# A change to a kernel

A Trainium2 kernel in raw Bass. Each change is traced through the code before it is run; then its result is given, and at the end why.

## The inputs

From the reference program:

~~~python
kernel_name = 'mk_rec_standalone_d1_rec_r8_401c7f'
~~~

The reference program's inputs, by name, type and shape:

~~~text
r_numerical_input: float32 [2048, 13]
r_categorical_inputs: int32 [2048, 26]
L0_rec_emb_tables: float32 [26, 12500, 128]
L0_rec_bw0: float32 [512, 13]
L0_rec_bb0: float32 [512]
L0_rec_bw1: float32 [256, 512]
L0_rec_bb1: float32 [256]
L0_rec_bw2: float32 [128, 256]
L0_rec_bb2: float32 [128]
L0_rec_tw0: float32 [1024, 480]
L0_rec_tb0: float32 [1024]
L0_rec_tw1: float32 [1024, 1024]
L0_rec_tb1: float32 [1024]
L0_rec_tw2: float32 [512, 1024]
L0_rec_tb2: float32 [512]
L0_rec_tw3: float32 [256, 512]
L0_rec_tb3: float32 [256]
L0_rec_tw4: float32 [1, 256]
L0_rec_tb4: float32 [1]
~~~

## The kernel

This version passes the check below.

~~~python
from contextlib import ExitStack
import concourse.bass as bass
from concourse import mybir
ALU = mybir.AluOpType
ACT = mybir.ActivationFunctionType
F32 = mybir.dt.float32
F32R = mybir.dt.float32r
I32 = mybir.dt.int32
P = 128
BATCH = 2048
TILE = 512
TILES = BATCH // TILE
SEG_UNITS = [2] * 8
SEGS = len(SEG_UNITS)
LOOP = (0, 6)
UNITS = BATCH // P
FIRST_UNIT = [sum(SEG_UNITS[:s]) for s in range(SEGS)]
WIDE = [P * n for n in SEG_UNITS]
BASE = [P * n for n in FIRST_UNIT]
TABLES = 26
VOCAB = 12500
D = 128
ITEMS = TABLES + 1
ITEM_PITCH = 32
PAIRS = ITEMS * (ITEMS - 1) // 2
TOP_IN = D + PAIRS + 1
DENSE = 13
S = 4
GRAM_M = (S - 1) * ITEM_PITCH + ITEMS
COLS = ITEMS - 1
GRAM_N = S * ITEM_PITCH
CHUNK = 4
CHUNKS = -(-TABLES // CHUNK)
WIDTH = [min(CHUNK, TABLES - CHUNK * k) for k in range(CHUNKS)]
GROUPS = 4
GRAMS = P // (S * GROUPS)
FWDS = -(-ITEMS // CHUNK)
PAIR_TILES = 3
PAIR_ROWS = [P, P, PAIRS + 1 - 2 * P]
BOT_SIZES = [512, 256, 128]
BOT_BLOCKS = 7
NB = TILES * BOT_BLOCKS
BOT_SPLIT = 6
L0, L1, L2, L3, L4 = 0, 8, 16, 20, 22
BLOCKS = 24
STREAM = 12
RAW_HEAD = 10
RAWC = 1024
def pair_at(n):
    return sum(ITEMS - 1 - i for i in range(n + 1, COLS))
def fwd_columns(f):
    top = ITEMS - CHUNK * f
    return range(max(0, top - CHUNK), top)
def unit_segment(U):
    return max(s for s in range(SEGS) if FIRST_UNIT[s] <= U)
def top_blocks(seg):
    return BLOCKS if WIDE[seg] == TILE else BLOCKS - 1
def front_steps(seg):
    steps = []
    for U in range(FIRST_UNIT[seg], FIRST_UNIT[seg] + SEG_UNITS[seg]):
        steps += [("chunk", U, k) for k in range(CHUNKS)] + gram_steps(U)
    return steps[AHEAD if seg > 0 else 0:]
def ahead_steps(seg):
    return [("chunk", FIRST_UNIT[seg], k) for k in range(AHEAD)] if seg < SEGS else []
def gram_steps(U):
    return [("gram", U, h) for h in range(GRAMS)]
def fwd_steps(seg, a, b):
    return [("fwd", seg, f) for f in range(a, b)]
def back_steps(seg, a, b):
    return [("back", seg, k) for k in range(a, b)]
def halves(blocks):
    return [x for b in blocks for x in ([("part", *b[1:]), b] if L1 <= b[2] < L3 else [b])]
def weave(blocks, front, lead):
    slots = halves(blocks)
    steps, put = front[:lead], lead
    for i, b in enumerate(slots):
        steps.append(b)
        upto = lead + round((len(front) - lead) * (i + 1) / len(slots))
        steps += front[put:upto]
        put = upto
    return steps
def head_schedule():
    bottoms = [("bottom", 0, b) for b in range(4)]
    for t in range(TILES + 1):
        for b in ((t + 1, 0), (t + 1, 1), (t, 4), (t + 1, 2), (t + 1, 3), (t, 5), (t - 1, 6)):
            if 0 <= b[0] < TILES:
                bottoms.append(("bottom", *b))
    at = {("bottom", 0, 3): [("raw", 3), ("pads",)], ("bottom", 0, 4): [("raw", 4)]}
    rest = [("raw", r) for r in range(5, RAW_HEAD)]
    for r, b in zip(rest, HEAD_RAW):
        at.setdefault(bottoms[b], []).append(r)
    front = front_steps(0)
    steps = [("raw", r) for r in range(3)]
    for i, b in enumerate(bottoms):
        steps.append(b)
        steps += at.get(b, [])
        for _ in range(HEAD_FRONT.count(i)):
            steps.append(front.pop(0))
    steps += front + [("split", 0, 0), ("split", 0, 1)]
    return steps + fwd_steps(0, 0, FWDS) + back_steps(0, 0, PAIR_TILES) + [("x0", 0)] + ahead_steps(1)
HEAD_FRONT = [3, 5, 8, 11, 14, 16, 18, 20, 21, 22, 23, 23, 24, 24, 25, 25, 26, 26, 27]
HEAD_RAW = [8, 10, 13, 16, 19]
def segment_schedule(seg):
    b = [("block", seg, b) for b in range(top_blocks(seg))]
    n = seg + 1
    if n == SEGS:
        return with_splits(halves(b), seg, None)
    steps = weave(b[:18], front_steps(n), LEAD)
    steps += halves(b[18:19])[:1] + fwd_steps(n, 0, 1) + b[18:19] + fwd_steps(n, 1, 3)
    steps += halves(b[19:20])[:1] + fwd_steps(n, 3, 5) + b[19:20] + fwd_steps(n, 5, 7) + b[20:21]
    steps += back_steps(n, 0, 2) + b[21:22] + back_steps(n, 2, 3) + [("x0", n)] + ahead_steps(n + 1) + b[22:]
    return with_splits(steps, seg, n)
AHEAD = 2
LEAD = 1
def with_splits(steps, seg, nxt):
    out, due = [], []
    for st in steps:
        if st[0] in ("part", "block"):
            out += due
            due = []
        out.append(st)
        if st[0] == "block" and L1 <= st[2] < L3:
            k = st[2] - L1 + 2
            if k < STREAM:
                due = [("split", seg, k)]
            elif nxt:
                due = [("split", nxt, k - STREAM)]
    return out + due
SCHEDULE = [head_schedule()] + [segment_schedule(s) for s in range(SEGS)]
def emptied_by(step):
    return "A" if step[0] == "fwd" else "B"
def number_steps():
    tp_at, tp_a, tp_d, blk_at, split_at = {}, {}, {}, {}, {}
    a = d = 0
    for st in (st for part in SCHEDULE for st in part):
        if st[0] in ("chunk", "fwd", "back"):
            tp_at[st] = len(tp_at) + 1
            a += 1
            d += emptied_by(st) == "B"
            tp_a[tp_at[st]], tp_d[tp_at[st]] = a, d
        elif st[0] in ("bottom", "block"):
            blk_at[st] = len(blk_at) + 1
            if st[2] < (BOT_SPLIT if st[0] == "bottom" else L4):
                split_at[st] = len(split_at) + 1
    return tp_at, tp_a, tp_d, blk_at, split_at
TP_AT, TP_A, TP_D, BLK_AT, SPLIT_AT = number_steps()
_a, _b = ("fwd", LOOP[0] + 1, 0), ("fwd", LOOP[0] + 2, 0)
PER_TP = TP_AT[_b] - TP_AT[_a]
PER_A = TP_A[TP_AT[_b]] - TP_A[TP_AT[_a]]
PER_D = TP_D[TP_AT[_b]] - TP_D[TP_AT[_a]]
PER_UNITS = SEG_UNITS[LOOP[0]]
PER_BLK = top_blocks(LOOP[0])
PER_WIDE = WIDE[LOOP[0]]
PER_SPLIT = L4
PER_GP = GRAMS * PER_UNITS
assert not any(n % 2 for n in (PER_TP, PER_UNITS, PER_SPLIT, PER_GP, STREAM))
def raw_number(seg, k):
    return RAW_HEAD + STREAM * seg + k + 1
def dlrm(nc, idx, xt, bw0, bw1, bw2, bias, w4, b4, wt0, wt3, wstream, tables, y):
    with ExitStack() as ctx:
        def sb(name, shape, dt):
            return ctx.enter_context(nc.sbuf_tensor(name, shape, dt))
        def sem(name):
            return ctx.enter_context(nc.semaphore(name))
        W0 = sb("W0", [P, 2, 4, 1024], F32R)
        W3 = sb("W3", [P, 2, RAWC], F32R)
        W4 = sb("W4", [P, 2, 2], F32R)
        Wring = sb("Wring", [P, 2, 2, RAWC], F32R)
        raw = sb("raw", [P, 2, RAWC], F32)
        w4raw = sb("w4raw", [P, 2], F32)
        A = sb("A", [P, 16, TILE], F32R)
        B = sb("B", [P, 16, TILE], F32R)
        staged = sb("staged", [P, 2, TILE], F32)
        bottom_out = sb("bottom_out", [P, BATCH], F32)
        biases = sb("biases", [P, 29], F32)
        bias4 = sb("bias4", [1, 1], F32)
        G = sb("G", [P, TABLES * D], F32)
        E = sb("E", [P, 2, P, ITEM_PITCH], F32R)
        X = sb("X", [P, ITEMS, P], F32)
        Z = sb("Z", [P, S, PAIRS + 1], F32)
        ident = sb("ident", [P, P], F32)
        idx_all = sb("idx_all", [P, UNITS * TABLES], I32)
        idx_unit = sb("idx_unit", [P, 2, TABLES], I32)
        tp = ctx.enter_context(nc.psum_tensor("tp", [P, 2, 512], F32))
        gp = ctx.enter_context(nc.psum_tensor("gp", [P, 2, GROUPS, 2, GRAM_N], F32))
        mp = ctx.enter_context(nc.psum_tensor("mp", [P, 2, 512], F32))
        R = X[:, :, 0:S * ITEMS].rearrange("q n (s m) -> q n s m", s=S)
        XS = B[:, 8:12, :].rearrange("p a b -> p (a b)")
        BW0 = B[:, 12, :]
        idx_landed = sem("idx_landed")
        small_landed = sem("small_landed")
        raw_landed = [sem(f"raw_landed{i}") for i in range(2)]
        table_offsets = sem("table_offsets")
        consts = sem("consts")
        pads = sem("pads")
        idx_step = sem("idx_step")
        idx_ready = sem("idx_ready")
        idx_copied = sem("idx_copied")
        gather_turn = sem("gather_turn")
        bank_turn = sem("bank_turn")
        gathered = [sem(f"gathered{k}") for k in range(CHUNKS)]
        w_hi, w_lo, w4_ready = sem("w_hi"), sem("w_lo"), sem("w4_ready")
        w4_hi = sem("w4_hi")
        tp_done, tp_act, tp_dve = sem("tp_done"), sem("tp_act"), sem("tp_dve")
        item0_hi, item0_lo = sem("item0_hi"), sem("item0_lo")
        pairs_added = sem("pairs_added")
        gp_done, gp_act, gp_dve = sem("gp_done"), sem("gp_act"), sem("gp_dve")
        x0_hi, x0_lo = sem("x0_hi"), sem("x0_lo")
        block_done = sem("block_done")
        block_emptied, h_hi, h_lo = sem("block_emptied"), sem("h_hi"), sem("h_lo")
        y_stored = sem("y_stored")
        block = ctx.enter_context(nc.Block())
        def run(engine, step):
            for part in SCHEDULE[:LOOP[0] + 1]:
                for kind, *a in part:
                    step(None, kind, *a)
            with engine.Fori(0, LOOP[1] - LOOP[0]) as it:
                for kind, *a in SCHEDULE[LOOP[0] + 1]:
                    step(it, kind, *a)
            for part in SCHEDULE[LOOP[1] + 1:]:
                for kind, *a in part:
                    step(None, kind, *a)
        def at(it, n, per):
            return n if it is None else n + it * per
        @block.sync
        def _(sp):
            sp.dma_start(idx_all[:], idx).then_inc(idx_landed, 16)
            loads = [(raw[0:96, 0, 0:512], bw0), (raw[0:96, 1, :], xt[0]),
                     (raw[:, 0, :], bw1), (raw[:, 1, 0:256], bw2), (raw[0:96, 0, :], xt[1])]
            loads += [(raw[:, (5 + k) % 2, :], wt0[:, k, :]) for k in range(4)]
            loads += [(raw[:, 1, :], wt3)]
            for r, (dst, src) in enumerate(loads):
                if r >= 2:
                    sp.wait_ge(w_lo, r - 1)
                sp.dma_start(dst, src).then_inc(raw_landed[r % 2], 16)
                if r == 1:
                    sp.dma_start(biases[:], bias).then_inc(small_landed, 16)
                    sp.dma_start(w4raw[:], w4).then_inc(small_landed, 16)
                    sp.dma_start(bias4[:], b4).then_inc(small_landed, 16)
            for k in range(2):
                sp.wait_ge(w_lo, raw_number(0, k) - 2)
                sp.dma_start(raw[:, k, :], wstream[k]).then_inc(raw_landed[k], 16)
            def reload(seg, k):
                sp.wait_ge(w_lo, seg * STREAM + raw_number(0, k))
                sp.dma_start(raw[:, k % 2, :], wstream[(k + 2) % STREAM]).then_inc(raw_landed[k % 2], 16)
            with sp.Fori(0, SEGS - 1) as seg:
                for k in range(STREAM):
                    reload(seg, k)
            for k in range(STREAM - 2):
                reload(SEGS - 1, k)
            sp.wait_ge(block_emptied, len(BLK_AT))
            sp.dma_start(y, bottom_out[0:1, :]).then_inc(y_stored, 16)
            sp.wait_ge(y_stored, 16)
        @block.gpsimd
        def _(pool):
            offs = X[:, 0:4, :].rearrange("p a b -> p (a b)").bitcast(I32)[:, 0:UNITS * TABLES]
            pool.iota(offs.rearrange("p (a t) -> p a t", t=TABLES), pattern=[[0, UNITS], [VOCAB, TABLES]],
                      base=0, channel_multiplier=0).then_inc(table_offsets, 1)
            pool.memset(ident[:], 0.0).then_inc(consts, 1)
            pool.wait_ge(consts, 1)
            pool.affine_select(out=ident[:], in_=ident[:], compare_op=ALU.not_equal, fill=1.0, base=0,
                               pattern=[[-1, P]], channel_multiplier=1).then_inc(consts, 1)
            pool.wait_ge(idx_ready, 1)
            def copy_indices(U, par):
                pool.tensor_copy(idx_unit[:, par, :], idx_all[:, bass.ds(U * TABLES, TABLES)]).then_inc(idx_copied, 1)
                pool.wait_ge(idx_copied, U + 1)
                pool.sem_inc(gather_turn, 1)
            def gather_unit(U, it=None):
                for k in range(CHUNKS):
                    if U > 0:
                        pool.wait_ge(tp_done, at(it, TP_AT["chunk", U - 1, k], PER_TP))
                    if k == 0:
                        copy_indices(at(it, U, PER_UNITS), U % 2)
                    else:
                        pool.sem_inc(gather_turn, 1)
                    for i in range(WIDTH[k]):
                        t = CHUNK * k + i
                        pool.indirect_dma_start(G[:, t * D:(t + 1) * D], None, tables,
                                                bass.IndirectOffsetOnAxis(idx_unit[:, U % 2, t:t + 1], 0)
                                                ).then_inc(gathered[k], 16)
            first = FIRST_UNIT[LOOP[0] + 1] + 1
            turns = min(LOOP[1] - LOOP[0], (UNITS - first) // PER_UNITS)
            for U in range(first):
                gather_unit(U)
            with pool.Fori(0, turns) as it:
                for U in range(first, first + PER_UNITS):
                    gather_unit(U, it)
            for U in range(first + PER_UNITS * turns, UNITS):
                gather_unit(U)
        def segment_out(seg, it):
            return bottom_out[:, bass.ds(at(it, BASE[seg], PER_WIDE), WIDE[seg])]
        def mp_bank(st):
            return (BLK_AT[st] - 1 if st[0] == "bottom" else st[2]) % 2
        def item0_source(U, it):
            seg = unit_segment(U)
            src = segment_out(seg, it).rearrange("d (s j g) -> d j g s", s=S, j=SEG_UNITS[seg])
            return src[:, U - FIRST_UNIT[seg]]
        def item0_views(U, it):
            return (*(E[:, h, :, 0].rearrange("d (g s) -> d g s", s=S) for h in range(2)), item0_source(U, it))
        def gram_views(s, U, h):
            rows = ITEM_PITCH if s < S - 1 else ITEMS
            q = P // S * (U - FIRST_UNIT[unit_segment(U)]) + GROUPS * h
            at_s = slice(s * ITEM_PITCH, s * ITEM_PITCH + ITEMS)
            u, v = (gp[32 * s:32 * s + rows, h % 2, :, i, at_s] for i in range(2))
            return X[32 * s:32 * s + rows, :, q:q + GROUPS].rearrange("p n i -> p i n"), u, v
        def tp_bank(st):
            return (TP_AT[st] - 1) % 2
        def chunk_views(U, k):
            hi, lo = (E[:, h, :, 1 + CHUNK * k:1 + CHUNK * k + WIDTH[k]].rearrange("d p i -> d i p") for h in range(2))
            src = tp[:, tp_bank(("chunk", U, k)), 0:WIDTH[k] * P]
            return hi, lo, src.rearrange("d (i p) -> d i p", i=WIDTH[k])
        def out_tiles(b):
            if b < L1:
                return A[:, b], A[:, 8 + b], 7 + b
            if b < L2:
                return B[:, b - L1], B[:, 8 + b - L1], 7 + b
            if b < L3:
                return A[:, b - L2], A[:, 4 + b - L2], 7 + b
            return B[:, 8 + b - L3], B[:, 10 + b - L3], 7 + b
        def bottom_tiles(t, b):
            if b < 4:
                return A[:, 8 * (t % 2) + b], A[:, 8 * (t % 2) + 4 + b], b
            return B[:, 4 * (t % 2) + b - 4], B[:, 4 * (t % 2) + b - 2], b
        def raw_parts(r):
            if r == 0:
                return raw[0:96, 0, 0:512], BW0[0:96], BW0, (32, 64)
            if r in (1, 4):
                half = XS[:, RAWC * (r // 4):RAWC * (r // 4 + 1)]
                return raw[0:96, r % 2, :], half[0:96], half, (64, 96)
            if r == 2:
                return raw[:, 0, :], Wring[:, 0, 0, :], Wring[:, 0, 1, :], (0, P)
            if r == 3:
                return raw[:, 1, 0:256], Wring[:, 1, 0, 0:256], Wring[:, 1, 1, 0:256], (0, P)
            if r < 9:
                return raw[:, r % 2, :], W0[:, 0, r - 5], W0[:, 1, r - 5], (0, P)
            return raw[:, 1, :], W3[:, 0], W3[:, 1], (0, P)
        def slot_used(seg, k):
            if seg == 0 and k < 2:
                return NB
            return BLK_AT["block", seg, L1 + k - 2] if k >= 2 else BLK_AT["block", seg - 1, L3 + k - 2]
        @block.scalar
        def _(act):
            def empty_split(it, st, col, w):
                n, ns = BLK_AT[st], SPLIT_AT[st]
                if ns > 2:
                    act.wait_ge(h_lo, at(it, ns - 2, PER_SPLIT))
                act.wait_ge(block_done, at(it, n, PER_BLK))
                act.activation(staged[:, (ns - 1) % 2, 0:w], mp[:, mp_bank(st), 0:w], ACT.Relu,
                               bias=biases[:, col:col + 1]).then_inc(block_emptied, 1)
            def step(it, kind, *a):
                st = (kind, *a)
                if kind == "raw":
                    r, = a
                    act.wait_ge(raw_landed[r % 2], 16 * (r // 2 + 1))
                    src, hi, _, _ = raw_parts(r)
                    act.activation(hi, src, ACT.Copy).then_inc(w_hi, 1)
                    if r == 3:
                        act.activation(W4[:, 0], w4raw[:], ACT.Copy).then_inc(w4_hi, 1)
                elif kind == "split":
                    seg, k = a
                    act.wait_ge(raw_landed[k % 2], at(it, 16 * ((raw_number(seg, k) - 1) // 2 + 1), 16 * STREAM // 2))
                    act.wait_ge(block_done, at(it, slot_used(seg, k), PER_BLK))
                    act.activation(Wring[:, k % 2, 0], raw[:, k % 2], ACT.Copy).then_inc(w_hi, 1)
                elif kind == "bottom":
                    t, b = a
                    if b < BOT_SPLIT:
                        empty_split(None, st, bottom_tiles(t, b)[2], TILE)
                    else:
                        act.wait_ge(block_done, BLK_AT[st])
                        act.activation(bottom_out[:, t * TILE:(t + 1) * TILE], mp[:, mp_bank(st), :], ACT.Relu,
                                       bias=biases[:, 6:7]).then_inc(block_emptied, 1)
                elif kind == "block":
                    seg, b = a
                    if b < L4:
                        empty_split(it, st, out_tiles(b)[2], WIDE[seg])
                    else:
                        act.wait_ge(block_done, at(it, BLK_AT[st], PER_BLK))
                        act.activation(bottom_out[0:1, bass.ds(at(it, BASE[seg] + (b - L4) * 256, PER_WIDE), 256)],
                                       mp[0:1, mp_bank(st), 0:256], ACT.Identity, bias=bias4[:]
                                       ).then_inc(block_emptied, 1)
                elif kind == "chunk":
                    U, k = a
                    if k == 0 and U > 0:
                        act.wait_ge(gp_done, at(it, GRAMS * U, PER_GP))
                    if k == CHUNKS - 1:
                        tile = BASE[unit_segment(U)] // TILE
                        act.wait_ge(block_emptied, BLK_AT["bottom", tile if it is None else TILES - 1, 6])
                        hi, _, src = item0_views(U, it)
                        act.activation(hi, src, ACT.Copy).then_inc(item0_hi, 1)
                    act.wait_ge(tp_done, at(it, TP_AT[st], PER_TP))
                    hi, _, src = chunk_views(U, k)
                    act.activation(hi, src, ACT.Copy).then_inc(tp_act, 1)
                elif kind == "gram":
                    U, h = a
                    seg = unit_segment(U)
                    if seg > 0 and U == FIRST_UNIT[seg] and h == 0:
                        act.wait_ge(pairs_added, at(it, FWDS * seg, FWDS))
                    act.wait_ge(gp_done, at(it, GRAMS * U + h + 1, PER_GP))
                    for s in range(S):
                        dst, u, _ = gram_views(s, U, h)
                        last = act.activation(dst, u, ACT.Copy, scale=0.5)
                    last.then_inc(gp_act, 1)
                elif kind == "fwd":
                    seg, f = a
                    act.wait_ge(tp_done, at(it, TP_AT[st], PER_TP))
                    rows, cols = WIDE[seg] // S, fwd_columns(f)
                    src = tp[0:rows, tp_bank(st), 0:len(cols) * P].rearrange("q (n s m) -> q n s m", s=S, m=ITEM_PITCH)
                    act.activation(R[0:rows, cols[0]:cols[-1] + 1], src[:, :, :, 0:ITEMS], ACT.Copy).then_inc(tp_act, 1)
                elif kind == "back":
                    seg, k = a
                    act.wait_ge(tp_done, at(it, TP_AT[st], PER_TP))
                    act.activation(B[0:PAIR_ROWS[k], 1 + k, 0:WIDE[seg]], tp[0:PAIR_ROWS[k], tp_bank(st), 0:WIDE[seg]],
                                   ACT.Copy).then_inc(tp_act, 1)
                elif kind == "x0":
                    seg, = a
                    act.activation(B[:, 0, 0:WIDE[seg]], segment_out(seg, it), ACT.Copy).then_inc(x0_hi, 1)
            act.wait_ge(small_landed, 48)
            run(act, step)
        @block.vector
        def _(dve):
            def minus_hi(dst, full, hi):
                return dve.tensor_tensor(dst, full, hi.bitcast(F32), ALU.subtract)
            def split_output(it, st, hi, lo, w):
                n = SPLIT_AT[st]
                whole = staged[:, (n - 1) % 2, 0:w]
                dve.wait_ge(block_emptied, at(it, BLK_AT[st], PER_BLK))
                dve.tensor_copy(hi[:, 0:w], whole).then_inc(h_hi, 1)
                dve.wait_ge(h_hi, at(it, n, PER_SPLIT))
                minus_hi(lo[:, 0:w], whole, hi[:, 0:w]).then_inc(h_lo, 1)
            def step(it, kind, *a):
                st = (kind, *a)
                if kind == "raw":
                    r, = a
                    dve.wait_ge(w_hi, r + 1)
                    src, hi, lo, (p0, p1) = raw_parts(r)
                    minus_hi(lo[p0:p1], src[p0:p1], hi[p0:p1]).then_inc(w_lo, 1)
                    if r == 3:
                        dve.wait_ge(w4_hi, 1)
                        minus_hi(W4[:, 1], w4raw[:], W4[:, 0]).then_inc(w4_ready, 1)
                elif kind == "pads":
                    dve.memset(E[:, :, :, ITEMS:ITEM_PITCH].bitcast(F32), 0.0).then_inc(pads, 1)
                    dve.memset(Z[:, :, PAIRS:PAIRS + 1], 0.0).then_inc(pads, 1)
                elif kind == "split":
                    seg, k = a
                    dve.wait_ge(w_hi, at(it, raw_number(seg, k), STREAM))
                    minus_hi(Wring[:, k % 2, 1], raw[:, k % 2], Wring[:, k % 2, 0]).then_inc(w_lo, 1)
                elif kind == "bottom":
                    t, b = a
                    if b < BOT_SPLIT:
                        hi, lo, _ = bottom_tiles(t, b)
                        split_output(None, st, hi, lo, TILE)
                elif kind == "block":
                    seg, b = a
                    if b < L4:
                        hi, lo, _ = out_tiles(b)
                        split_output(it, st, hi, lo, WIDE[seg])
                elif kind == "chunk":
                    U, k = a
                    if k == CHUNKS - 1:
                        dve.wait_ge(item0_hi, at(it, U + 1, PER_UNITS))
                        hi, lo, src = item0_views(U, it)
                        minus_hi(lo, src, hi).then_inc(item0_lo, 1)
                    dve.wait_ge(tp_act, at(it, TP_A[TP_AT[st]], PER_A))
                    hi, lo, src = chunk_views(U, k)
                    minus_hi(lo, src, hi).then_inc(tp_dve, 1)
                elif kind == "gram":
                    U, h = a
                    dve.wait_ge(gp_act, at(it, GRAMS * U + h + 1, PER_GP))
                    for s in range(S):
                        dst, _, v = gram_views(s, U, h)
                        last = dve.tensor_tensor(dst, v, dst, ALU.add)
                    last.then_inc(gp_dve, 1)
                elif kind == "fwd":
                    seg, f = a
                    dve.wait_ge(tp_act, at(it, TP_A[TP_AT[st]], PER_A))
                    rows = WIDE[seg] // S
                    for n in fwd_columns(f):
                        if n < COLS:
                            last = dve.tensor_tensor(Z[0:rows, :, pair_at(n):pair_at(n) + COLS - n],
                                                     R[0:rows, n, :, n + 1:ITEMS],
                                                     R[0:rows, n + 1:ITEMS, :, n].rearrange("q m s -> q s m"), ALU.add)
                    last.then_inc(pairs_added, 1)
                elif kind == "back":
                    seg, k = a
                    dve.wait_ge(tp_act, at(it, TP_A[TP_AT[st]], PER_A))
                    minus_hi(B[0:PAIR_ROWS[k], 5 + k, 0:WIDE[seg]], tp[0:PAIR_ROWS[k], tp_bank(st), 0:WIDE[seg]],
                             B[0:PAIR_ROWS[k], 1 + k, 0:WIDE[seg]]).then_inc(tp_dve, 1)
                elif kind == "x0":
                    seg, = a
                    dve.wait_ge(x0_hi, at(it, seg + 1, 1))
                    minus_hi(B[:, 4, 0:WIDE[seg]], segment_out(seg, it), B[:, 0, 0:WIDE[seg]]).then_inc(x0_lo, 1)
            n_idx = UNITS * TABLES
            scratch = X[:].rearrange("p a b -> p (a b)")
            offs = scratch[:, 0:n_idx].bitcast(I32)
            wrap, clamped = scratch[:, 512:512 + n_idx], scratch[:, 1024:1024 + n_idx]
            dve.wait_ge(idx_landed, 16)
            dve.tensor_scalar(wrap, idx_all[:], 0.0, float(VOCAB), ALU.is_lt, ALU.mult).then_inc(idx_step, 1)
            dve.wait_ge(idx_step, 1)
            dve.tensor_tensor(clamped, wrap, idx_all[:], ALU.add).then_inc(idx_step, 1)
            dve.wait_ge(idx_step, 2)
            dve.tensor_scalar(clamped, clamped, 0.0, float(VOCAB - 1), ALU.max, ALU.min).then_inc(idx_step, 1)
            dve.wait_ge(idx_step, 3)
            dve.wait_ge(table_offsets, 1)
            dve.tensor_tensor(idx_all[:], clamped, offs, ALU.add).then_inc(idx_ready, 1)
            dve.wait_ge(small_landed, 48)
            run(dve, step)
        @block.tensor
        def _(pe):
            def products(st, k_tiles, width=TILE, half=None):
                out = mp[:, mp_bank(st), 0:width]
                last_k = len(k_tiles) - 1
                for k, (whi, wlo, xhi, xlo, wait) in enumerate(k_tiles):
                    if half is not None and k * 2 // len(k_tiles) != half:
                        continue
                    if wait:
                        pe.wait_ge(*wait)
                    o = out[0:whi.shape[1]]
                    pe.matmul(o, whi, xhi, start=(k == 0), stop=False)
                    pe.matmul(o, whi, xlo, start=False, stop=False)
                    last = pe.matmul(o, wlo, xhi, start=False, stop=(k == last_k))
                if half != 0:
                    last.then_inc(block_done, 1)
            def wait_for_bank(it, st):
                last = TP_AT[st] - 2
                if last < 1:
                    return
                if next(emptied_by(x) for x, n in TP_AT.items() if n == last) == "A":
                    pe.wait_ge(tp_act, at(it, TP_A[last], PER_A))
                else:
                    pe.wait_ge(tp_dve, at(it, TP_D[last], PER_D))
                if st[0] != "chunk":
                    pe.sem_inc(bank_turn, 1)
            def step(it, kind, *a):
                st = (kind, *a)
                halved = kind == "part" or kind == "block" and L1 <= a[1] < L3
                if kind in ("bottom", "block") and BLK_AT[st] > 2 and not halved:
                    back = 1 if kind == "block" and a[1] == 0 and top_blocks(max(a[0] - 1, 0)) % 2 else 2
                    pe.wait_ge(block_emptied, at(it, BLK_AT[st] - back, PER_BLK))
                if kind == "bottom":
                    t, b = a
                    if b < 4:
                        pe.wait_ge(w_lo, 2 if t < 2 else 5)
                        pe.matmul(mp[:, mp_bank(st), :], BW0[0:96, b * P:(b + 1) * P],
                                  XS[0:96, t * TILE:(t + 1) * TILE], start=True, stop=True).then_inc(block_done, 1)
                    elif b < 6:
                        m = b - 4
                        pe.wait_ge(w_lo, 3)
                        products(st, [(Wring[:, 0, 0, k * 256 + m * P:k * 256 + (m + 1) * P],
                                       Wring[:, 0, 1, k * 256 + m * P:k * 256 + (m + 1) * P],
                                       *bottom_tiles(t, k)[:2], (h_lo, SPLIT_AT["bottom", t, k])) for k in range(4)])
                    else:
                        pe.wait_ge(w_lo, 4)
                        products(st, [(Wring[:, 1, 0, k * P:(k + 1) * P], Wring[:, 1, 1, k * P:(k + 1) * P],
                                       *bottom_tiles(t, 4 + k)[:2], (h_lo, SPLIT_AT["bottom", t, 4 + k]))
                                      for k in range(2)])
                elif kind in ("part", "block"):
                    seg, b = a
                    w = WIDE[seg]
                    def ready(first, k):
                        return (h_lo, at(it, SPLIT_AT["block", seg, first + k], PER_SPLIT))
                    if b < L1:
                        if b == 0:
                            pe.wait_ge(w_lo, RAW_HEAD)
                            pe.wait_ge(x0_lo, at(it, seg + 1, 1))
                            pe.wait_ge(tp_dve, at(it, TP_D[TP_AT["back", seg, PAIR_TILES - 1]], PER_D))
                        rows = [P] + PAIR_ROWS
                        products(st, [(W0[0:rows[k], 0, k, b * P:(b + 1) * P], W0[0:rows[k], 1, k, b * P:(b + 1) * P],
                                       B[0:rows[k], k, 0:w], B[0:rows[k], 4 + k, 0:w], None) for k in range(4)], w)
                    elif b < L3:
                        q, blk = b - L1, ("block", seg, b)
                        if kind == "part":
                            pe.wait_ge(block_emptied, at(it, BLK_AT[blk] - 2, PER_BLK))
                            pe.wait_ge(w_lo, at(it, raw_number(seg, q), STREAM))
                        src, first = (A, L0) if b < L2 else (B, L1)
                        start = b in (L1, L2)
                        products(blk, [(Wring[:, q % 2, 0, k * P:(k + 1) * P], Wring[:, q % 2, 1, k * P:(k + 1) * P],
                                        src[:, k, 0:w], src[:, 8 + k, 0:w], ready(first, k) if start else None)
                                       for k in range(8)], w, half=0 if kind == "part" else 1)
                    elif b < L4:
                        m = b - L3
                        products(st, [(W3[:, 0, k * 256 + m * P:k * 256 + (m + 1) * P],
                                       W3[:, 1, k * 256 + m * P:k * 256 + (m + 1) * P],
                                       A[:, k, 0:w], A[:, 4 + k, 0:w], ready(L2, k) if m == 0 else None)
                                      for k in range(4)], w)
                    else:
                        if seg == 0:
                            pe.wait_ge(w4_ready, 1)
                        c = slice((b - L4) * 256, (b - L4 + 1) * 256)
                        products(st, [(W4[:, 0, k:k + 1], W4[:, 1, k:k + 1], B[:, 8 + k, c], B[:, 10 + k, c],
                                       ready(L3, k) if b == L4 else None) for k in range(2)], 256)
                elif kind == "chunk":
                    U, k = a
                    pe.wait_ge(gathered[k], at(it, 16 * WIDTH[k] * (U + 1), 16 * WIDTH[k] * PER_UNITS))
                    wait_for_bank(it, st)
                    for i in range(WIDTH[k]):
                        t = CHUNK * k + i
                        last = pe.transpose(tp[:, tp_bank(st), i * P:(i + 1) * P], G[:, t * D:(t + 1) * D], ident[:])
                    last.then_inc(tp_done, 1)
                elif kind == "gram":
                    U, h = a
                    if U == 0 and h == 0:
                        pe.wait_ge(pads, 2)
                        pe.wait_ge(idx_ready, 1)
                    if h == 0:
                        pe.wait_ge(tp_dve, at(it, TP_D[TP_AT["chunk", U, CHUNKS - 1]], PER_D))
                        pe.wait_ge(item0_lo, at(it, U + 1, PER_UNITS))
                    if GRAMS * U + h >= 2:
                        pe.wait_ge(gp_dve, at(it, GRAMS * U + h - 1, PER_GP))
                    for i in range(GROUPS):
                        p = S * (GROUPS * h + i)
                        last = pe.matmul(gp[0:GRAM_M, h % 2, i].rearrange("p h n -> p (h n)"),
                                         E[:, 0, p:p + S, :].rearrange("d s m -> d (s m)")[:, 0:GRAM_M],
                                         E[:, :, p:p + S, :].rearrange("d h s m -> d h (s m)"),
                                         start=True, stop=True)
                    last.then_inc(gp_done, 1)
                elif kind == "fwd":
                    seg, f = a
                    if f == 0:
                        pe.wait_ge(gp_dve, at(it, GRAMS * (FIRST_UNIT[seg] + SEG_UNITS[seg]), PER_GP))
                    wait_for_bank(it, st)
                    rows = WIDE[seg] // S
                    for i, n in enumerate(fwd_columns(f)):
                        last = pe.transpose(tp[0:rows, tp_bank(st), i * P:i * P + GRAM_M], X[0:GRAM_M, n, 0:rows],
                                            ident[0:GRAM_M, 0:GRAM_M])
                    last.then_inc(tp_done, 1)
                elif kind == "back":
                    seg, k = a
                    f = max(f for f in range(FWDS) for n in fwd_columns(f) if n < COLS and pair_at(n) < P * (k + 1))
                    pe.wait_ge(pairs_added, at(it, FWDS * seg + f + 1, FWDS))
                    wait_for_bank(it, st)
                    rows = WIDE[seg] // S
                    for s in range(S):
                        last = pe.transpose(tp[0:PAIR_ROWS[k], tp_bank(st), s * rows:(s + 1) * rows],
                                            Z[0:rows, s, k * P:k * P + PAIR_ROWS[k]], ident[0:rows, 0:rows])
                    last.then_inc(tp_done, 1)
            pe.wait_ge(consts, 2)
            run(pe, step)
def kernel(**inputs):
    import numpy as np
    import concourse.bacc as bacc
    from concourse import mybir as mb
    from concourse.bass_utils import run_bass_kernel_spmd
    v = {k.replace("L0_rec_", ""): np.asarray(a) for k, a in inputs.items()}
    idx = [v["r_categorical_inputs"][b:b + w].reshape(S, n, P // S, TABLES).transpose(2, 0, 1, 3).reshape(P, -1)
           for b, w, n in zip(BASE, WIDE, SEG_UNITS)]
    xt3 = np.zeros((96, BATCH), np.float32)
    bw03 = np.zeros((96, BOT_SIZES[0]), np.float32)
    for q in range(3):
        xt3[32 * q:32 * q + DENSE] = v["r_numerical_input"].T
        bw03[32 * q:32 * q + DENSE] = v["bw0"].T
    def k_major(w):
        out, k = w.shape
        return w.T.reshape(k // P, P, out).transpose(1, 0, 2)
    def m_blocks(w):
        out, k = w.shape
        return w.reshape(out // P, P, k // P, P).transpose(0, 3, 2, 1).reshape(out // P, P, k)
    order = [D + m * (m - 1) // 2 + n for n in reversed(range(COLS)) for m in range(n + 1, ITEMS)]
    cols = list(range(D)) + order + [TOP_IN - 1]
    w0 = np.zeros((1024, 4 * P), np.float32)
    w0[:, :TOP_IN] = v["tw0"][:, cols]
    bias = np.concatenate([v[n].reshape(-1, P) for n in ("bb0", "bb1", "bb2", "tb0", "tb1", "tb2", "tb3")]).T
    arrays = {
        "idx": np.concatenate(idx, axis=1),
        "xt": np.stack([xt3[:, :RAWC], xt3[:, RAWC:]]),
        "bw0": bw03,
        "bw1": k_major(v["bw1"]).reshape(P, -1),
        "bw2": k_major(v["bw2"]).reshape(P, -1),
        "bias": bias,
        "w4": v["tw4"].reshape(2, P).T,
        "b4": v["tb4"].reshape(1, 1),
        "wt0": k_major(w0),
        "wt3": k_major(v["tw3"]).reshape(P, -1),
        "wstream": np.concatenate([m_blocks(v["tw1"]), m_blocks(v["tw2"])]),
        "tables": v["emb_tables"].reshape(TABLES * VOCAB, D),
    }
    arrays = {k: np.ascontiguousarray(a) for k, a in arrays.items()}
    nc = bacc.Bacc("TRN2", target_bir_lowering=False, num_devices=1)
    t = {k: nc.dram_tensor(k, a.shape, mb.dt.from_np(a.dtype), kind="ExternalInput").ap() for k, a in arrays.items()}
    y = nc.dram_tensor("y", (1, BATCH), mb.dt.from_np(np.dtype("float32")), kind="ExternalOutput").ap()
    dlrm(nc, t["idx"], t["xt"], t["bw0"], t["bw1"], t["bw2"], t["bias"], t["w4"], t["b4"], t["wt0"], t["wt3"],
         t["wstream"], t["tables"], y)
    r = run_bass_kernel_spmd(nc, [arrays], core_ids=[0])
    return r.results[0]["y"].reshape(BATCH, 1)
~~~

## The check

Each version is built for the chip and then run in the instruction-level simulator with its race detector on. The run must end, and the outputs must be finite and agree with the reference within bounds. A version can fail by a data race, a semaphore race, a deadlock, NaN or inf, wrong values, a read of memory that it has not written, or a refusal by the build. The simulator fills memory that was never written with NaN and refuses most reads of bytes that still belong to an earlier tile.

## Change 1, to the kernel above

~~~diff
--- before.py
+++ after.py
@@ -55,10 +55,11 @@
     return max(s for s in range(SEGS) if FIRST_UNIT[s] <= U)
 def top_blocks(seg):
     return BLOCKS if WIDE[seg] == TILE else BLOCKS - 1
+PAUSE = ("pause",)
 def front_steps(seg):
     steps = []
     for U in range(FIRST_UNIT[seg], FIRST_UNIT[seg] + SEG_UNITS[seg]):
-        steps += [("chunk", U, k) for k in range(CHUNKS)] + gram_steps(U)
+        steps += [("chunk", U, k) for k in range(CHUNKS)] + [PAUSE] + gram_steps(U)
     return steps[AHEAD if seg > 0 else 0:]
 def ahead_steps(seg):
     return [("chunk", FIRST_UNIT[seg], k) for k in range(AHEAD)] if seg < SEGS else []
@@ -78,7 +79,7 @@
         upto = lead + round((len(front) - lead) * (i + 1) / len(slots))
         steps += front[put:upto]
         put = upto
-    return steps
+    return [st for st in steps if st != PAUSE]
 def head_schedule():
     bottoms = [("bottom", 0, b) for b in range(4)]
     for t in range(TILES + 1):
@@ -87,17 +88,17 @@
                 bottoms.append(("bottom", *b))
     at = {("bottom", 0, 3): [("raw", 3), ("pads",)], ("bottom", 0, 4): [("raw", 4)]}
     rest = [("raw", r) for r in range(5, RAW_HEAD)]
-    for r, b in zip(rest, HEAD_RAW):
-        at.setdefault(bottoms[b], []).append(r)
-    front = front_steps(0)
+    for r, i in zip(rest, HEAD_RAW):
+        at.setdefault(bottoms[i], []).append(r)
+    front = [st for st in front_steps(0) if st != PAUSE]
     steps = [("raw", r) for r in range(3)]
     for i, b in enumerate(bottoms):
         steps.append(b)
         steps += at.get(b, [])
         for _ in range(HEAD_FRONT.count(i)):
             steps.append(front.pop(0))
-    steps += front + [("split", 0, 0), ("split", 0, 1)]
-    return steps + fwd_steps(0, 0, FWDS) + back_steps(0, 0, PAIR_TILES) + [("x0", 0)] + ahead_steps(1)
+    steps += front + fwd_steps(0, 0, FWDS) + [("x0", 0)] + back_steps(0, 0, 2) + ahead_steps(1) + back_steps(0, 2, 3)
+    return steps + [("split", 0, 0), ("split", 0, 1)]
 HEAD_FRONT = [3, 5, 8, 11, 14, 16, 18, 20, 21, 22, 23, 23, 24, 24, 25, 25, 26, 26, 27]
 HEAD_RAW = [8, 10, 13, 16, 19]
 def segment_schedule(seg):
@@ -106,12 +107,12 @@
     if n == SEGS:
         return with_splits(halves(b), seg, None)
     steps = weave(b[:18], front_steps(n), LEAD)
-    steps += halves(b[18:19])[:1] + fwd_steps(n, 0, 1) + b[18:19] + fwd_steps(n, 1, 3)
-    steps += halves(b[19:20])[:1] + fwd_steps(n, 3, 5) + b[19:20] + fwd_steps(n, 5, 7) + b[20:21]
-    steps += back_steps(n, 0, 2) + b[21:22] + back_steps(n, 2, 3) + [("x0", n)] + ahead_steps(n + 1) + b[22:]
+    steps += halves(b[18:19]) + fwd_steps(n, 0, 2)
+    steps += halves(b[19:20])[:1] + fwd_steps(n, 2, 5) + b[19:20] + fwd_steps(n, 5, 7) + b[20:21]
+    steps += [("x0", n)] + back_steps(n, 0, 1) + b[21:22] + back_steps(n, 1, 2) + ahead_steps(n + 1) + b[22:] + back_steps(n, 2, 3)
     return with_splits(steps, seg, n)
-AHEAD = 2
-LEAD = 1
+AHEAD = 1
+LEAD = 0
 def with_splits(steps, seg, nxt):
     out, due = [], []
     for st in steps:
@@ -123,9 +124,7 @@
             k = st[2] - L1 + 2
             if k < STREAM:
                 due = [("split", seg, k)]
-            elif nxt:
-                due = [("split", nxt, k - STREAM)]
-    return out + due
+    return out + ([("split", nxt, 0), ("split", nxt, 1)] if nxt else [])
 SCHEDULE = [head_schedule()] + [segment_schedule(s) for s in range(SEGS)]
 def emptied_by(step):
     return "A" if step[0] == "fwd" else "B"
@@ -290,7 +289,9 @@
         def segment_out(seg, it):
             return bottom_out[:, bass.ds(at(it, BASE[seg], PER_WIDE), WIDE[seg])]
         def mp_bank(st):
-            return (BLK_AT[st] - 1 if st[0] == "bottom" else st[2]) % 2
+            if st[0] == "bottom":
+                return (BLK_AT[st] - 1) % 2
+            return 1 if st[2] == top_blocks(st[1]) - 1 else st[2] % 2
         def item0_source(U, it):
             seg = unit_segment(U)
             src = segment_out(seg, it).rearrange("d (s j g) -> d j g s", s=S, j=SEG_UNITS[seg])
@@ -534,7 +535,7 @@
                 st = (kind, *a)
                 halved = kind == "part" or kind == "block" and L1 <= a[1] < L3
                 if kind in ("bottom", "block") and BLK_AT[st] > 2 and not halved:
-                    back = 1 if kind == "block" and a[1] == 0 and top_blocks(max(a[0] - 1, 0)) % 2 else 2
+                    back = 1 if kind == "block" and a[1] == top_blocks(a[0]) - 1 and a[1] % 2 == 0 else 2
                     pe.wait_ge(block_emptied, at(it, BLK_AT[st] - back, PER_BLK))
                 if kind == "bottom":
                     t, b = a
@@ -561,11 +562,12 @@
                     if b < L1:
                         if b == 0:
                             pe.wait_ge(w_lo, RAW_HEAD)
-                            pe.wait_ge(x0_lo, at(it, seg + 1, 1))
-                            pe.wait_ge(tp_dve, at(it, TP_D[TP_AT["back", seg, PAIR_TILES - 1]], PER_D))
+                        x_ready = [(x0_lo, at(it, seg + 1, 1))]
+                        x_ready += [(tp_dve, at(it, TP_D[TP_AT["back", seg, k]], PER_D)) for k in range(PAIR_TILES)]
                         rows = [P] + PAIR_ROWS
                         products(st, [(W0[0:rows[k], 0, k, b * P:(b + 1) * P], W0[0:rows[k], 1, k, b * P:(b + 1) * P],
-                                       B[0:rows[k], k, 0:w], B[0:rows[k], 4 + k, 0:w], None) for k in range(4)], w)
+                                       B[0:rows[k], k, 0:w], B[0:rows[k], 4 + k, 0:w], x_ready[k] if b == 0 else None)
+                                      for k in range(4)], w)
                     elif b < L3:
                         q, blk = b - L1, ("block", seg, b)
                         if kind == "part":
~~~

### Trace

1. Hunks in order.
 - `PAUSE` enters `front_steps` between a unit's chunks and grams; `weave` and `head_schedule` filter it out.
 - Head tail: fwd, x0(0), back 0-1, chunk(2,0), back 2, then splits (0,0) and (0,1) (B[0..7], tp, Wring).
 - Segment tail: block 18 unsplit by fwd; x0 moves before back 0; the backs spread around blocks 21 and 22; back 2 goes last.
 - `AHEAD` 2→1, `LEAD` 1→0.
 - `with_splits`: the next segment's splits 0 and 1 go to the segment end (Wring, raw, w_hi, w_lo).
 - `mp_bank`: the last block goes to bank 1; `back` changes to match (block_emptied).
 - Block 0: the waits on x0_lo and tp_dve are spread over the four k tiles.

2. Does the schedule build? `PAUSE` is a module name set before use. `AHEAD` and `LEAD` are set before `SCHEDULE`. `front_steps(1)` drops chunk(2,0), and `ahead_steps(1)` gives exactly that chunk. In `weave`, 31 fronts go over 8+20=28 slots, and the last `upto` is `len(front)`, so all are placed. The head pops 19 of 30 fronts and appends the rest. `ahead_steps(8)` is empty. No chunk is lost or doubled.

3. Loop numbering. The head has 14+7+3+1=25 tp steps; its tail is back1=23, chunk(2,0)=24, back2=25. Segment 0 has 13 chunks at 26-38, fwd at 39-45, back0=46, back1=47, chunk(4,0)=48, back2=49. So PER_TP is 24, PER_A 24, PER_D 17. chunk(2,0) to chunk(4,0) is 24, and chunk(2,1)=26 to chunk(4,1)=50 is 24. The asserted periods 24, 2, 22 and 16 are even.

4. Does `wait_for_bank` pick the same kind of predecessor on every trip? Step 26 looks at 24 (a chunk, B) and 27 at 25 (back2, B). On later trips they look at 48 and 49, again a chunk and back2. back0 (46) looks at 44 and back1 (47) at 45, both fwd, so tp_act. chunk 48 looks at 46, back2 49 at 47, both tp_dve. Segment 6's schedule is static and has no ahead chunk; there back2 looks at back0. The tp banks stay protected.

5. Gathers: `first`=3 and turns=min(6, 13//2)=6. Units 3 and 4 wait on chunks 2 and 3 at 24·it; the last trip reaches units 13 and 14, and unit 15 is static. Linear numbering from step 3 makes each value right. The ahead chunk waits `gathered[0]`, whose gather needs only chunk(U-1,0), an earlier PE step. No cycle.

6. mp banks. WIDE is 256, so top_blocks is 23 and the last block is 22. Blocks 20, 21, 22 use banks 0, 1, 1.
 Block 22 now follows 21 in the same bank: `a[1] == top_blocks(a[0]) - 1 and a[1] % 2 == 0` gives back=1, so it waits until block 21 is emptied.
 Next block 0 uses bank 0, last used by 20; back=2 waits for 21 to be emptied, which implies 20. Block 1 uses bank 1 and waits BLK_AT-2, which is block 22.
 First trip: block 0 is number 29, and bottoms 27 and 28 use banks 0 and 1. Block 0 waits 27, block 1 waits 28. The ACT read uses the same `mp_bank(st)`. PSUM collisions, which the Trainium skill's PSUM page says the hardware does not arbitrate, are closed by these waits.

7. Does x0 overwrite B[0] and B[4] while blocks 16-19 still read them? ACT meets block 20 first, and its `empty_split` does `act.wait_ge(block_done, ...BLK_AT[st])`. The TensorE page states that matmuls complete in program order, so 19 is finished. DVE's lo write follows `x0_hi`. The backs write B[1..3] and B[5..7] later still on ACT; their lo writes follow tp_act. In the head all 28 bottoms precede x0, and ACT waited for bottom (3,6). Closed.

8. Does x0 read finished bottom_out? Chunk 6 of the same segment came earlier on ACT with `act.wait_ge(block_emptied, BLK_AT["bottom", ...])`, statically for the tile and in the loop for tile 3. The y write of block 22 for segment s touches s's columns, while x0 reads s+1's. DVE's x0 read of s is finished because block 0 of s waits x0_lo.

9. Block 0 with scattered waits. Tile k=0 reads B[0], B[4], and waits x0_lo≥seg+1. Tile k=1 reads B[1], B[5], which back0 writes (`B[..,1 + k..]`, `B[..,5 + k..]`). `x_ready[1]` is back0's TP_D, and tiles 2 and 3 match back1 and back2. TP_D counts the chunk between back1 and back2 too, and DVE runs the same order, so the counts are exact. Head back0 has TP_D 15 and segment 0's next back0 has 32: difference 17. Blocks 1-7 follow block 0 on the PE queue after all four waits. Can the late back2 starve block 0? back2 precedes block 0 in every engine's list and depends on pairs_added from earlier fwd steps. It ends.

10. Splits. The order of w_hi and w_lo stays 2..11, then next 0 and 1, so `raw_number` still names the right count. Split(n,0) waits block_done of block 18 and split(n,1) of block 19, the last readers of Wring slots 0 and 1. The removed `elif nxt` leaves `due` empty for k=12 and 13. Reload k=10 waits w_lo of split(seg,10) and loads wstream[0]; k=11 is alike. The part of block 8 in the next segment waits w_lo raw_number(seg,0), which comes eight blocks later, so no wait loop. In the head, split (0,0) after back2 waits block_done 28, already met.

11. E, X and Z. The ahead chunk at k=0 waits gp_done 8·U, so E is free. The first gram of a segment waits pairs_added 7·seg before X is overwritten. Z: fwd of the next segment writes on DVE after DVE passed back2's tp_act, which followed PE's transposes of Z. All fwds of n lie behind block 18, after the weave's grams; fwd 0 waits gp_dve for all of them. back0 needs the pairs of its fwd steps, and all seven fwd steps of n come before it in the list.

12. Cross-engine cycle check around the tail: PE does 20, back0, 21, back1, chunk, 22, back2. Each of these waits (h_lo of 20, h_lo of 21, block_emptied 21, tp_dve of back0 and back1) names a step earlier in the shared list, and ACT and DVE take that same list. Block 22's new back=1 wait needs only ACT's block 21 step, itself waiting h_lo ns-2 from block 19. No cycle.

13. Weighing. The riskiest new access is block 22 in the bank that block 21 used, closed by the back=1 wait. Next is the early x0 into B[0], closed by ACT's block_done wait at block 20. No suspicion led to a failure, and no buffer, shape or operand kind is new. The version is forecast to pass.

Verdict before the run: it passes the check (chance of passing: 92 in 100).

### Result

The version passed the check.

## Why change 1 passed

A near version failed with a data race:

~~~text
RaceCondition: Single-core race (core 0)
READ(B) without proper synchronization with prior op WRITE(B) which is DVE instruction #344, but this READ is only synchronized with DVE instructions through #343.
Prior Instruction I-2606 : DVE TensorTensor wait:S[tp_act]>=R[DVE_tmp_2603] out=[dt.float32r@B_set+3584:[[8192, 96], [1, 256]]] in=[dt.float32@tp_set:[[1024, 96], [1, 256]], dt.float32@B_set+1536:[[8192, 96], [1, 256]]] op=AluOpType.subtract  update:S[tp_dve]++1
[cut]
~~~

From that version to this one (the hunks that bear on the fault; 4 others are left out):

~~~diff
--- before.py
+++ after.py
@@ -98,6 +98,6 @@
         for _ in range(HEAD_FRONT.count(i)):
             steps.append(front.pop(0))
-    steps += front + [("split", 0, 0), ("split", 0, 1)]
-    return steps + fwd_steps(0, 0, FWDS) + back_steps(0, 0, PAIR_TILES) + [("x0", 0)] + ahead_steps(1)
+    steps += front + fwd_steps(0, 0, FWDS) + [("x0", 0)] + back_steps(0, 0, 2) + ahead_steps(1) + back_steps(0, 2, 3)
+    return steps + [("split", 0, 0), ("split", 0, 1)]
 HEAD_FRONT = [3, 5, 8, 11, 14, 16, 18, 20, 21, 22, 23, 23, 24, 24, 25, 25, 26, 26, 27]
 HEAD_RAW = [8, 10, 13, 16, 19]
@@ -107,13 +107,11 @@
     if n == SEGS:
         return with_splits(halves(b), seg, None)
-    steps = weave(b[:17], front_steps(n), LEAD)
-    h = halves(b[17:20])
-    for f in range(6):
-        steps += [h[f]] + fwd_steps(n, f, f + 1)
-    steps += fwd_steps(n, 6, 7) + b[20:21] + back_steps(n, 0, 2) + [("x0", n)] + b[21:22] + ahead_steps(n + 1) + back_steps(n, 2, 3)
-    steps += b[22:]
+    steps = weave(b[:18], front_steps(n), LEAD)
+    steps += halves(b[18:19]) + fwd_steps(n, 0, 2)
+    steps += halves(b[19:20])[:1] + fwd_steps(n, 2, 5) + b[19:20] + fwd_steps(n, 5, 7) + b[20:21]
+    steps += [("x0", n)] + back_steps(n, 0, 1) + b[21:22] + back_steps(n, 1, 2) + ahead_steps(n + 1) + b[22:] + back_steps(n, 2, 3)
     return with_splits(steps, seg, n)
 AHEAD = 1
-LEAD = 1
+LEAD = 0
 def with_splits(steps, seg, nxt):
     out, due = [], []
~~~

The loop body `SCHEDULE[1]` runs with base values that come from the head: block 0 waits `at(it, TP_D[TP_AT["back", seg, k]], PER_D)`, with seg 0's values plus 17 per trip. By the code, this is exact only if the head's tail puts the steps emptied to `tp_dve` in the same order as a segment's tail.

In this version it does. The head runs back 0, back 1, chunk(2,0), back 2, which gives TP_D 15, 16, 17, 18. Segment 0 gives 32, 33, 34, 35, each 17 more. The line that keeps it right is `back_steps(0, 0, 2) + ahead_steps(1) + back_steps(0, 2, 3)`.

The near version's head had `back_steps(0, 0, PAIR_TILES) + [("x0", 0)] + ahead_steps(1)`, so back 2 was 17 and the chunk 18, while its segment tail already put `ahead_steps(n + 1)` before `back_steps(n, 2, 3)`, making back 2 number 35. On the second trip block 0 waited for 17 + 17 = 34, one short. That fits the message: the write is back 2's low part (`B_set+3584`, 96 rows, that is `B[:, 7]`), and the read is synchronised only through #343, not #344. The reader is not named; likely it is block 0's last k tile. In the kernel before the change both tails ran the three backs before the ahead chunks: 17 and 34.

On a chip. No chip run of this version is shown, and a pass in the simulator leaves that open.

The trace in hindsight. The forecast was right. Step 3 decided it by laying the head tail and segment 0's tail side by side: back 2 is 25 and then 49, a difference of 24, equal to PER_TP. In the near version it would be 24 and then 49.

Step 9 is weak where it matters: it tested the period on back 0 alone, 15 to 32. The near version gives the same pair, so that number could not have shown the fault. Back 2, 18 to 35, was covered only by "DVE runs the same order, so the counts are exact", which the code bears out. The result agrees with step 9 on the spread waits of block 0, in the simulator. No step rested on left-out lines.

To carry over. When steps are reordered in a loop whose wait values are a base from the unrolled head plus a fixed amount per trip, recompute the count of every moved step in the head and in the first trip; one that did not move can agree while its neighbour is one short.
